# A change to a kernel

A Trainium2 kernel in raw Bass. Each change is traced through the code before it is run; then its result is given, and at the end why.

## The inputs

From the reference program:

~~~python
kernel_name = 'mk_xattn_ffn_d2_seqx_r8_e7f5ba'
~~~

The reference program's inputs, by name, type and shape:

~~~text
x: float32 [16, 128, 256]
ctx_2048: float32 [16, 128, 256]
mask_Bx1x2048_fk1: float32 [16, 1, 256]
L0_xattn_ssm_kernel: float32 [16, 256]
L0_xattn_D: float32 [16]
L0_ffn_gate_w: float32 [1024, 256]
L0_ffn_gate_b: float32 [1024]
L0_ffn_val_w: float32 [1024, 256]
L0_ffn_val_b: float32 [1024]
L0_ffn_out_w: float32 [256, 1024]
L0_ffn_out_b: float32 [256]
L1_xattn_Wq: float32 [128, 128]
L1_xattn_bq: float32 [128]
L1_xattn_Wk: float32 [128, 128]
L1_xattn_bk: float32 [128]
L1_xattn_Wv: float32 [128, 128]
L1_xattn_bv: float32 [128]
L1_ffn_Wc: float32 [512, 256]
L1_ffn_temperature: float32 []
L1_ffn_genes: float32 [512, 32]
L1_ffn_Wd: float32 [256, 32]
L1_ffn_Wu: float32 [256, 32]
L1_ffn_norm_w: float32 [256]
L1_ffn_scale: float32 []
~~~

## The kernel

This version passes the check below. Parts that the changes do not touch are left out, as marked.

~~~python
from contextlib import ExitStack
import concourse.bass as bass
from concourse import mybir
F32 = mybir.dt.float32
BF16 = mybir.dt.bfloat16
U32 = mybir.dt.uint32
ALU = mybir.AluOpType
ACT = mybir.ActivationFunctionType
AX = mybir.AxisListType
P = 128
MAGIC = 12582912.0
LN_EPS = 1e-5
# ... lines 13 to 16 left out
def split3(eng, whole, rest, parts):
    eng.tensor_copy(parts[0], whole)
    eng.drain()
    eng.tensor_tensor(rest, whole, parts[0], ALU.subtract)
    eng.drain()
    eng.tensor_copy(parts[1], rest)
    eng.drain()
    eng.tensor_tensor(parts[2], rest, parts[1], ALU.subtract)
def build(nc, a, out):
    B, C, L = a["x"].shape
    H, HD = a["ssm"].shape[0], C // a["ssm"].shape[0]
    HID = a["gate_w"].shape[0]
    G, GD = a["genes"].shape
    KL, KH, KG = L // P, HID // P, G // P
    QK_SCALE = 1.0 / float(HD) ** 0.5
    TERM_Q, TERM_K = (0, 0, 0, 1, 1, 2), (0, 1, 2, 0, 1, 0)
    NT = len(TERM_Q)
    ROWS, GRP = 2 * HD * NT, H // 2
    ROW_MASK, ROW_MAX = ROWS, ROWS + NT
    K_MAX, K_ALL = ROWS + NT, ROWS + NT + 6
    assert C == P and L == 2 * P and HD == 8 and K_ALL <= P
    scr_toep = nc.dram_tensor("scr_toep", [H, P + L], F32, kind="Internal").ap()
    scr_toeps = nc.dram_tensor("scr_toeps", [H, P, L], F32, kind="Internal").ap()
# ... lines 40 to 42 left out
    scr_o = nc.dram_tensor("scr_o", [2, H, HD + 1, L], F32, kind="Internal").ap()
    scr_r = nc.dram_tensor("scr_r", [2, H, L], F32, kind="Internal").ap()
    with ExitStack() as ctx:
        def sb(name, shape, dt=F32):
            return ctx.enter_context(nc.sbuf_tensor(name, shape, dt))
        def sem(name):
            return ctx.enter_context(nc.semaphore(name))
        banks = [ctx.enter_context(nc.psum_tensor(f"bank{i}", [P, 512], F32)) for i in range(8)]
        ident = sb("ident", [P, P])
        ident16 = sb("ident16", [P, P], BF16)
        half_neg = sb("half_neg", [P, 16])
        wgvT = sb("wgvT", [P, KL, 2 * HID], BF16)
        woT = sb("woT", [P, KH, L], BF16)
        wqkvT = sb("wqkvT", [P, 3, P])
        wcT = sb("wcT", [P, KL, G])
# ... lines 58 to 67 left out
        mask_cols = sb("mask_cols", [P, B, KL])
        yT = sb("yT", [P, KL, B, C])
# ... lines 70 to 76 left out
        toep_row = sb("toep_row", [H, P + L])
        d_col = sb("d_col", [H, 1])
# ... lines 79 to 84 left out
        one_rows = sb("one_rows", [6, H, L], BF16)
# ... lines 86 to 88 left out
        cT = sb("cT", [P, KL, B, C])
        qT = sb("qT", [P, KL, B, C])
        toep = [sb(f"toep{k}", [P, L]) for k in range(2)]
        kv = [sb(f"kv{k}", [P, KL * B, HD, HD]) for k in range(2)]
        x_all = yT[:].rearrange("p s b c -> p (s b c)").rearrange("p (b l) -> p b l", l=L)
        ctx_all = [kv[k][:].rearrange("p s j i -> p (s j i)").rearrange("p (b l) -> p b l", l=L) for k in range(2)]
        prod = w_raw[:].rearrange("p a n -> p (a n)")[:, 0:KL * B * HD * HD].rearrange(
# ... lines 96 to 114 left out
        y_in = sb("y_in", [P, KL, P])
# ... lines 116 to 118 left out
        xqT = inside("qT", [P, KL, P], BF16)
# ... lines 120 to 136 left out
        v_aug = [sb(f"v_aug{k}", [P, KL, H, 32]) for k in range(2)]
        QS = [inside("w_raw", [P, GRP, L], BF16) for k in range(2)]
# ... lines 139 to 146 stand in the diff
        o_den = inside("kv0", [P, L])
# ... lines 148 to 154 left out
        xrT = inside("kv0", [P, KL, P])
# ... lines 156 to 168 left out
        def s(name):
            if name not in made:
                made[name] = ctx.enter_context(nc.semaphore(name))
            return made[name]
# ... lines 173 to 177 left out
        bank16 = [b[:].bitcast(BF16) for b in banks]
# ... lines 179 to 185 stand in the diff
            sp.sem_inc(s("qk_parts_free"), 1)
# ... lines 187 to 189 left out
            halves = (slice(0, B // 2), slice(B // 2, B))
# ... lines 191 to 214 left out
            for k in range(2):
                sp.dma_start(toep[k][:], scr_toeps[k]).then_inc(s(f"toep{k}_loaded"), 16)
            for h in range(H):
# ... lines 218 to 229 left out
            with sp.Fori(0, H // 2 - 1) as i:
                for k in range(2):
                    sp.wait_ge(s(f"toep{k}_free"), 1)
                    sp.sem_inc(s(f"toep{k}_free"), -1)
                    sp.dma_start(toep[k][:], scr_toeps[2 * i + 2 + k]).then_inc(s(f"toep{k}_loaded"), 16)
# ... lines 235 to 245 left out
            for run in (3, 2, 1):
                terms = slice(first, first + run)
# ... lines 248 to 251 left out
            for k in range(2):
                sp.dma_start(KS[k][ROW_MAX:ROW_MAX + 6, :, :], one_rows[:]).then_inc(s("ks_ones_in"), 16)
# ... lines 254 to 275 left out
            def write_qk_parts(k):
# ... lines 277 to 279 left out
                for run in (3, 2, 1):
                    terms = slice(first, first + run)
# ... lines 282 to 285 left out
            def write_attention(k):
# ... lines 287 to 293 stand in the diff
                sp.sem_inc(s("o_written"), -64)
                sp.sem_inc(s("o_quad_free"), 1)
                at = k * H * (HD + 1) * L + HD * L
                sp.dma_start(den32[:], bass.AP(scr_o.tensor, at, [[(HD + 1) * L, H], [32, L // 32], [1, 32]])
# ... lines 298 to 300 left out
                sp.dma_start(o_nat[:], scr_o[k, :, 0:HD, :]).then_inc(s("o_nat_loaded"), 16)
            def load_stacked_qk(b, k):
# ... lines 303 to 308 left out
                sp.dma_start(QS[k][ROW_MASK:ROW_MASK + NT, :, :],
                             bass.AP(scr_mask.tensor, at, [[L, NT], [0, GRP], [1, L]])).then_inc(s("qs_loaded"), 16)
                sp.dma_start(KS[k][ROW_MASK:ROW_MASK + NT, :, :],
                             bass.AP(scr_mask.tensor, at + NT * L, [[L, NT], [0, H], [1, L]])).then_inc(s("qs_loaded"), 16)
                stacked = "(g c) t l -> (c t) g l"
                sp.dma_start(QS[k][0:ROWS, :, :], scr_q[k].rearrange(stacked, g=GRP)).then_inc(s("qs_loaded"), 16)
                for j in range(2):
                    rows = slice(ROWS // 2 * j, ROWS // 2 * (j + 1))
                    sp.dma_start(KS[k][rows, :, :].rearrange("r (g j) l -> r g j l", j=2)[:, :, j, :],
                                 scr_k[k].rearrange(stacked, g=GRP)[rows]).then_inc(s("qs_loaded"), 16)
            def spread_inverses(k):
# ... lines 320 to 322 left out
                sp.wait_ge(s("den_written"), 16)
# ... lines 324 to 333 stand in the diff
                sp.dma_start(out[b], res[:]).then_inc(s("res_out"), 16)
# ... lines 335 to 340 left out
            load_stacked_qk(0, 0)
# ... lines 342 to 403 stand in the diff
            spread_inverses(1)
# ... lines 405 to 409 left out
        def _(pool):
            pool.memset(ident[:], 0.0)
            pool.memset(ident16[:], 0.0)
# ... lines 413 to 420 left out
            for m in (ident, ident16):
# ... lines 422 to 424 left out
            pool.affine_select(out=rows[:, :, 0, :], in_=rows[:, :, 0, :], compare_op=ALU.is_ge, fill=0.0, base=2,
                               pattern=[[0, GRP], [0, L]], channel_multiplier=-1)
            pool.affine_select(out=rows[:, :, 1, :], in_=rows[:, :, 1, :], compare_op=ALU.is_ge, fill=0.0, base=-3,
                               pattern=[[0, GRP], [0, L]], channel_multiplier=1)
# ... lines 429 to 452 left out
            split3(pool, aug[:], aug_rest[:], [aug_parts[:, :, n, :] for n in range(3)])
# ... lines 454 to 465 left out
            split3(pool, bias_nat[:], bias_nat[:], [bias_parts[:, n] for n in range(3)])
# ... lines 467 to 469 left out
            with pool.Fori(0, H // 2) as i:
                for k in range(2):
# ... lines 472 to 474 left out
                    shape = [P, KL * B, HD, HD]
# ... lines 476 to 526 left out
            def split_qk():
# ... lines 528 to 532 left out
                split3(pool, qk[:], qk_rest[:], [qk_parts[:, n, :, :] for n in range(3)])
# ... lines 534 to 558 left out
            def final_sum(k):
                pool.wait_ge(s("up_ready"), 1)
                pool.sem_inc(s("up_ready"), -1)
                pool.wait_ge(s("res_out"), 16)
# ... lines 563 to 573 stand in the diff
            normalise_x1(1)
# ... lines 575 to 582 left out
            normalise_x2(1)
            scale_parts(0)
# ... lines 585 to 600 stand in the diff
            rms_of_xn3(0)
# ... lines 602 to 610 stand in the diff
                normalise_x3(1)
                rms_of_xn3(1)
# ... lines 613 to 622 stand in the diff
                normalise_x3(0)
                rms_of_xn3(0)
# ... lines 625 to 634 stand in the diff
            normalise_x3(1)
# ... lines 636 to 658 stand in the diff
            rms_of_xn3(0)
# ... lines 660 to 669 left out
        def _(act):
# ... lines 671 to 678 left out
            act.dma_start(scr_toeps, bass.AP(scr_toep.tensor, P, [[P + L, H], [-1, P], [1, L]])).then_inc(
# ... lines 680 to 685 left out
            def sequence(dst, n):
                act.wait_ge(s(f"x_T{n % 2}_ready"), 1)
                act.sem_inc(s(f"x_T{n % 2}_ready"), -1)
                act.activation(dst[:, :, 2 * n:2 * n + 2, :].rearrange("p s b c -> p b s c"),
                               banks[6 + n % 2][:].rearrange("p (b s c) -> p b s c", b=2, c=C), ACT.Copy
# ... lines 691 to 693 left out
            for n in range(3):
                for half in range(2):
                    act.wait_ge(s("w_T_ready"), 1)
                    act.sem_inc(s("w_T_ready"), -1)
                    src = bank16[2 * n + half][:, :].rearrange("p (k c) -> p k c", c=P)
                    if n < 2:
                        for dk in range(KL):
                            dst = wgvT[:, dk, HID * n + 512 * half:HID * n + 512 * (half + 1)]
                            act.activation(dst.rearrange("p (k c) -> p k c", c=P), src[:, 4 * dk:4 * dk + 4, :], ACT.Copy)
                    else:
                        dst = woT[:, 4 * half:4 * half + 4, :].rearrange("p k (o c) -> p (k o) c", c=P)
                        act.activation(dst, src, ACT.Copy)
# ... lines 706 to 709 left out
            act.activation(wqkvT[:].rearrange("p n c -> p (n c)"), banks[0][:, 0:3 * P], ACT.Copy)
            act.activation(mask_cols[:].rearrange("p b k -> p (b k)"), banks[0][:, 3 * P:3 * P + KL * B], ACT.Copy)
            for dk in range(KL):
                act.activation(wcT[:, dk, :], banks[1 + dk][:], ACT.Copy)
            act.wait_ge(s("clear_act"), 1)
            act.sem_inc(s("clear_act"), -1)
            act.activation(wduT[0:GD, :], banks[3][0:GD, :], ACT.Copy)
# ... lines 717 to 724 left out
            def collect(q):
# ... lines 726 to 730 left out
                act.activation(o_quad[:, q, :], O[:, 0:L], ACT.Copy).then_inc(s("o_bank_free"), 1)
# ... lines 732 to 744 left out
            def copy_xqT():
                act.wait_ge(s("banks56_filled"), 1)
                act.sem_inc(s("banks56_filled"), -1)
                act.activation(xqT[:].rearrange("p k t -> p (k t)"), X5[:, 0:L], ACT.Copy, bias=-MAGIC).then_inc(
                    s("banks56_copied"), 1)
            def copy_xrT():
                act.wait_ge(s("bank7_filled"), 1)
                act.sem_inc(s("bank7_filled"), -1)
                act.activation(xrT[:].rearrange("p k t -> p (k t)"), X7[:, 0:L], ACT.Copy).then_inc(s("bank7_copied"), 1)
            def copy_s6T():
                act.wait_ge(s("banks56_filled"), 1)
                act.sem_inc(s("banks56_filled"), -1)
                act.activation(s6T[:], bank16[5][:, 0:P], ACT.Copy).then_inc(s("banks56_copied"), 1)
            def copy_logits(k):
                act.wait_ge(s("bank7_filled"), 1)
                act.sem_inc(s("bank7_filled"), -1)
                act.activation(logits[k][:], X7[:], ACT.Copy).then_inc(s("logits_ready"), 1)
                act.drain().then_inc(s("bank7_free"), 1)
            def quantise_hidden():
                act.wait_ge(s("sh_ready"), 1)
                act.sem_inc(s("sh_ready"), -1)
                for half in range(2):
                    cols = slice(512 * half, 512 * (half + 1))
                    act.activation(hid[:, cols], hid[:, cols], ACT.Copy, scale=col(SH), bias=MAGIC).then_inc(s("hq_ready"), 1)
# ... lines 769 to 773 left out
            def copy_hidden_T():
                for half, bank in enumerate((X5, X6)):
                    act.wait_ge(s("banks56_filled"), 1)
                    act.sem_inc(s("banks56_filled"), -1)
                    act.activation(hqT[:, 4 * half:4 * half + 4, :].rearrange("p k t -> p (k t)"), bank[:], ACT.Copy,
# ... lines 779 to 783 left out
            def copy_wT():
                act.wait_ge(s("gene_bank_filled"), 1)
                act.sem_inc(s("gene_bank_filled"), -1)
                act.activation(wT[:].rearrange("p k t -> p (k t)"), X7[:], ACT.Copy).then_inc(s("gene_bank_copied"), 1)
            def copy_exprT():
                act.wait_ge(s("gene_bank_filled"), 1)
                act.sem_inc(s("gene_bank_filled"), -1)
                act.activation(exprT[:], X7[:, 0:P], ACT.Copy).then_inc(s("gene_bank_copied"), 1)
            def tanh_down():
                act.wait_ge(s("gene_bank_filled"), 1)
                act.sem_inc(s("gene_bank_filled"), -1)
# ... lines 795 to 804 stand in the diff
            tanh_gate(0, 0)
# ... lines 806 to 814 left out
            copy_xqT()
# ... lines 816 to 824 stand in the diff
            exps(4, 5)
# ... lines 826 to 833 left out
            exps(12, 13)
# ... lines 835 to 843 stand in the diff
            exps(4, 5)
# ... lines 845 to 855 left out
            collect(2)
# ... lines 857 to 865 stand in the diff
                exps(2, 3)
# ... lines 867 to 879 left out
                exps(14, 15)
# ... lines 881 to 892 stand in the diff
                exps(4, 5)
# ... lines 894 to 905 left out
                exps(14, 15)
# ... lines 907 to 918 stand in the diff
            exps(4, 5)
# ... lines 920 to 931 left out
            exps(14, 15)
# ... lines 933 to 944 stand in the diff
            square_xn3()
# ... lines 946 to 953 left out
            exps(14, 15)
# ... lines 955 to 964 stand in the diff
            square_xn3()
# ... lines 966 to 974 left out
# ... lines 975 to 984 stand in the diff
# ... lines 985 to 1012 left out
        def _(pe):
# ... lines 1014 to 1019 left out
            def sequence(src, n, of_x):
                pe.wait_ge(s(f"seq_T{n % 2}_taken"), 1)
                pe.sem_inc(s(f"seq_T{n % 2}_taken"), -1)
                for b in range(2):
                    for sh in range(KL):
                        at = (KL * b + sh) * P
                        mm = pe.transpose(banks[6 + n % 2][:, at:at + P], src[:, b, sh * P:(sh + 1) * P], ident[:])
                mm.then_inc(s(f"x_T{n % 2}_ready") if of_x else s(f"ctx_T{n % 2}_ready"), 1)
# ... lines 1028 to 1031 left out
            for n in range(3):
                pe.wait_ge(s("w_int_ready"), 1)
                pe.sem_inc(s("w_int_ready"), -1)
                for half in range(2):
                    for m in range(8):
# ... lines 1037 to 1040 left out
                        mm = pe.transpose(bank16[2 * n + half][:, m * P:(m + 1) * P], w_int[n][:, at:at + P], ident16[:])
                    mm.then_inc(s("w_T_ready"), 1)
# ... lines 1043 to 1056 left out
            pe.transpose(banks[0][:, 3 * P:3 * P + KL * B], mask_nat[:], ident[0:KL * B, 0:KL * B])
            for dk in range(KL):
                for k in range(KG):
                    pe.transpose(banks[1 + dk][:, k * P:(k + 1) * P], wc_raw[:, k, dk * P:(dk + 1) * P], ident[:])
            for n in range(2):
                for k in range(2):
                    mm = pe.transpose(banks[3][0:GD, (2 * n + k) * P:(2 * n + k + 1) * P], wdu_raw[:, n, k, :], ident[:])
            mm.then_inc(s("small_T_ready"), 1)
# ... lines 1065 to 1069 left out
            def operands(k):
                pe.wait_ge(s(f"toep{k}_loaded"), 16)
                pe.sem_inc(s(f"toep{k}_loaded"), -16)
# ... lines 1073 to 1076 left out
            def convolve(k, last):
                rhs = kv[k][:].rearrange("p (s b) j i -> p s (b j i)", b=B)
                for lh in range(KL):
                    for bh in range(2):
                        cols = slice(512 * bh, 512 * (bh + 1))
                        for sh in range(lh + 1):
                            mm = pe.matmul(banks[4 * k + 2 * lh + bh][:], toep[k][:, (lh - sh) * P:(lh - sh + 1) * P],
                                           rhs[:, sh, cols], start=(sh == 0), stop=(sh == lh))
                mm.then_inc(s(f"conv{k}_ready"), 1)
# ... lines 1086 to 1090 left out
            with pe.Fori(0, H // 4 - 1) as i:
# ... lines 1092 to 1102 left out
            def maxima(k, *ns):
                for h in ns:
                    pe.wait_ge(s(f"max{h % 2}_free"), 1)
                    pe.sem_inc(s(f"max{h % 2}_free"), -1)
                    for th in range(KL):
                        mm = pe.matmul(M[h % 2][:, th * L:(th + 1) * L], QS[k][0:K_MAX, h // 2, th * P:(th + 1) * P],
                                       KS[k][0:K_MAX, h, :], start=True, stop=True)
                    mm.then_inc(s(f"max{h % 2}_ready"), 1)
# ... lines 1111 to 1116 stand in the diff
                    for sh in range(KL):
                        mm = pe.matmul(SC[n % 2][:, sh * L:(sh + 1) * L], KS[k][0:K_ALL, h, sh * P:(sh + 1) * P],
                                       QS[k][0:K_ALL, h // 2, :], start=True, stop=True)
                    mm.then_inc(s(f"scores{n % 2}_ready"), 1)
            def values(k, q):
                pe.wait_ge(s("o_bank_free"), 1)
                pe.sem_inc(s("o_bank_free"), -1)
                for sh in range(KL):
                    for jj in range(4):
                        mm = pe.matmul(O[32 * jj:32 * jj + 32, 0:L], v_aug[k][:, sh, heads[4 * q + jj], :],
                                       probs[(4 * q + jj) % 8][:, sh * L:(sh + 1) * L], start=(sh == 0), stop=(sh == 1))
                mm.then_inc(s("o_bank_ready"), 1)
            def gates(half):
                for n, bank in enumerate((X5, X6)):
# ... lines 1131 to 1140 left out
                    for k in range(KL):
# ... lines 1142 to 1144 left out
            def transpose_y():
# ... lines 1146 to 1149 left out
                for sh in range(KL):
                    mm = pe.transpose(X7[:, sh * P:(sh + 1) * P], y_in[:, sh, :], ident[:])
                mm.then_inc(s("y_T_ready"), 1)
# ... lines 1153 to 1164 left out
                pe.matmul(X6[:, 0:L], wqkvT[:, 0, :], xn2[:], start=True, stop=True).then_inc(s("qk_bank_ready"), 1)
# ... lines 1166 to 1173 stand in the diff
                pe.sem_inc(s("xq_ready"), -1)
                pe.wait_ge(s("bank5_free"), 1)
                pe.sem_inc(s("bank5_free"), -1)
                for n in range(KL):
                    mm = pe.transpose(X5[:, n * P:(n + 1) * P], xq[k][:, n * P:(n + 1) * P], ident[:])
                mm.then_inc(s("banks56_filled"), 1)
            def transpose_s6(k):
# ... lines 1181 to 1184 left out
                pe.transpose(bank16[5][:, 0:P], s6[k][:], ident16[:]).then_inc(s("banks56_filled"), 1)
            def transpose_xr(k):
# ... lines 1187 to 1190 left out
                for n in range(KL):
                    mm = pe.transpose(X7[:, n * P:(n + 1) * P], xr[k][:, n * P:(n + 1) * P], ident[:])
                mm.then_inc(s("bank7_filled"), 1)
# ... lines 1194 to 1197 left out
            def logits_product():
                pe.wait_ge(s("bank7_copied"), 1)
                pe.sem_inc(s("bank7_copied"), -1)
                for k in range(KL):
                    mm = pe.matmul(X7[:], xrT[:, k, :], wcT[:, k, :], start=(k == 0), stop=(k == KL - 1))
                mm.then_inc(s("bank7_filled"), 1)
            def transpose_hidden():
# ... lines 1205 to 1208 left out
                for half, bank in enumerate((X5, X6)):
                    pe.wait_ge(s("hq_ready"), 1)
                    pe.sem_inc(s("hq_ready"), -1)
                    for m in range(4):
                        n = 4 * half + m
                        mm = pe.transpose(bank[:, m * P:(m + 1) * P], hid[:, n * P:(n + 1) * P], ident[:])
                    mm.then_inc(s("banks56_filled"), 1)
            def ffn_product():
                for half in range(2):
                    pe.wait_ge(s("banks56_copied"), 1)
                    pe.sem_inc(s("banks56_copied"), -1)
                    for k in range(KH // 2 * half, KH // 2 * (half + 1)):
                        mm = pe.matmul(X5[:, 0:L], hqT[:, k, :], woT[:, k, :], start=(k == 0), stop=(k == KH - 1))
                mm.then_inc(s("ffn_ready"), 1)
# ... lines 1223 to 1229 left out
            def project_v():
                pe.wait_ge(s("bank7_free"), 1)
                pe.sem_inc(s("bank7_free"), -1)
                for sh in range(KL):
                    mm = pe.matmul(X7[:, sh * P:(sh + 1) * P], ctx_m[:, sh * P:(sh + 1) * P], wqkvT[:, 2, :],
                                   start=True, stop=True)
                mm.then_inc(s("v_bank_ready"), 1)
                pe.drain().then_inc(s("ctx_m_free"), 1)
            def transpose_weights():
# ... lines 1239 to 1242 left out
                for k in range(KG):
                    mm = pe.transpose(X7[:, k * P:(k + 1) * P], w_top[:, k * P:(k + 1) * P], ident[:])
                mm.then_inc(s("gene_bank_filled"), 1)
            def expressed():
                pe.wait_ge(s("gene_bank_copied"), 1)
                pe.sem_inc(s("gene_bank_copied"), -1)
                for k in range(KG):
                    mm = pe.matmul(X7[:, 0:P], genes[:, k, :], wT[:, k, :], start=(k == 0), stop=(k == KG - 1))
                mm.then_inc(s("gene_bank_filled"), 1)
            def down_up():
# ... lines 1253 to 1266 stand in the diff
            transpose_s6(0)
# ... lines 1268 to 1289 left out
            gates0()
# ... lines 1291 to 1303 stand in the diff
            maxima(1, 1)
# ... lines 1305 to 1326 left out
            values(0, 2)
# ... lines 1328 to 1340 stand in the diff
            maxima(0, 1)
# ... lines 1342 to 1364 left out
            values(1, 2)
# ... lines 1366 to 1371 stand in the diff
            ffn_product()
# ... lines 1373 to 1379 stand in the diff
                first_maxima(1)
# ... lines 1381 to 1406 left out
                scores(0, 14, 15)
# ... lines 1408 to 1413 stand in the diff
                maxima(1, 10, 11)
                transpose_weights()
                expressed()
# ... lines 1417 to 1423 stand in the diff
                maxima(0, 1)
# ... lines 1425 to 1449 left out
                scores(1, 14, 15)
# ... lines 1451 to 1456 stand in the diff
                maxima(0, 10, 11)
                transpose_weights()
                expressed()
# ... lines 1460 to 1466 stand in the diff
            maxima(1, 1)
# ... lines 1468 to 1490 left out
            scores(0, 14, 15)
# ... lines 1492 to 1497 stand in the diff
            maxima(1, 10, 11)
            transpose_weights()
            expressed()
# ... lines 1501 to 1507 stand in the diff
            first_scores(1)
# ... lines 1509 to 1526 left out
            scores(1, 14, 15)
# ... lines 1528 to 1533 stand in the diff
            expressed()
# ... lines 1535 to 1541 stand in the diff
            maxima(1, 2)
# ... lines 1543 to 1558 left out
            values(0, 2)
# ... lines 1560 to 1565 stand in the diff
            expressed()
# ... lines 1567 to 1573 stand in the diff
            values(1, 0)
# ... lines 1575 to 1596 left out
        def _(dve):
            for name in ("conv0_free", "conv1_free", "x_b_free", "mask_b_free", "tanh_free",
                         "max0_free", "max1_free"):
# ... lines 1600 to 1611 left out
            for n in range(B // 2):
                for b in (2 * n, 2 * n + 1):
                    mm = dve.tensor_scalar(x_all[:, b, :], x_all[:, b, :], mv_all[:, b, 0:1], rstd_all[:, b:b + 1],
                                           ALU.subtract, ALU.mult)
                mm.then_inc(s("xn_ready"), 1)
# ... lines 1617 to 1635 left out
            with dve.Fori(0, H // 4) as i:
                for n in range(4):
# ... lines 1638 to 1641 left out
                    for lh in range(KL):
                        for bh in range(2):
                            r = slice(lh * B + bh * (B // 2), lh * B + (bh + 1) * (B // 2))
# ... lines 1645 to 1655 left out
            dve.wait_ge(s("mask32_in"), 16 * H)
            dve.sem_inc(s("mask32_in"), -(16 * H))
# ... lines 1658 to 1664 left out
            def maxima(*ns):
                for h in ns:
                    dve.wait_ge(s(f"max{h % 2}_ready"), 1)
                    dve.sem_inc(s(f"max{h % 2}_ready"), -1)
                    dve.tensor_reduce(neg_max[:, :, h:h + 1], M[h % 2][:].rearrange("p (t s) -> p t s", s=L), AX.X,
                                      ALU.max, negate=True).then_inc(s(f"max{h % 2}_free"), 1)
# ... lines 1671 to 1753 left out
            def value_operand(b, k):
# ... lines 1755 to 1758 left out
                for sh in range(KL):
                    mm = dve.scalar_tensor_tensor(v_aug[k][:, sh, :, 0:HD], bv[:].rearrange("p (h d) -> p h d", d=HD),
# ... lines 1761 to 1763 left out
                mm.then_inc(s("bank7_free"), 1)
                dve.drain().then_inc(s("v_aug_ready"), 1)
            def inverse_denominators(b):
                dve.wait_ge(s("den_loaded"), 16)
                dve.sem_inc(s("den_loaded"), -16)
# ... lines 1769 to 1776 stand in the diff
                dve.sem_inc(s("dx_ready"), -1)
# ... lines 1778 to 1798 left out
            bias_and_mask_qk()
# ... lines 1800 to 1806 stand in the diff
            maxima(8, 9)
            value_operand(1, 1)
# ... lines 1809 to 1822 stand in the diff
            maxima(8, 9)
            value_operand(2, 0)
            second_sum(1)
            maxima(10, 11)
# ... lines 1827 to 1833 stand in the diff
            bias_and_mask_qk()
# ... lines 1835 to 1841 stand in the diff
            maxima(8, 9)
            value_operand(3, 1)
            second_sum(0)
            maxima(10, 11)
# ... lines 1846 to 1852 stand in the diff
                topk_round()
# ... lines 1854 to 1857 left out
                maxima(4, 5)
# ... lines 1859 to 1865 stand in the diff
                top_weights()
# ... lines 1867 to 1869 left out
                maxima(10, 11)
# ... lines 1871 to 1877 stand in the diff
                topk_round()
# ... lines 1879 to 1882 left out
                maxima(4, 5)
# ... lines 1884 to 1890 stand in the diff
                top_weights()
# ... lines 1892 to 1894 left out
                maxima(10, 11)
# ... lines 1896 to 1902 stand in the diff
            topk_round()
# ... lines 1904 to 1906 left out
            bias_and_mask_qk()
# ... lines 1908 to 1914 stand in the diff
            maxima(8, 9)
            value_operand(14, 0)
            second_sum(1)
            maxima(10, 11)
# ... lines 1919 to 1925 stand in the diff
            topk_round()
            maxima(0, 1)
            statistics_x3(0)
            maxima(2, 3)
# ... lines 1930 to 1936 stand in the diff
            maxima(10, 11)
# ... lines 1938 to 1944 stand in the diff
            topk_round()
            maxima(0, 1)
            statistics_x3(1)
# ... lines 1948 to 1961 stand in the diff
            topk_round()
# ... lines 1963 to 2004 left out
~~~

## The check

Each version is built for the chip and then run in the instruction-level simulator with its race detector on. The run must end, and the outputs must be finite and agree with the reference within bounds. A version can fail by a data race, a semaphore race, a deadlock, NaN or inf, wrong values, a read of memory that it has not written, or a refusal by the build. The simulator fills memory that was never written with NaN and refuses most reads of bytes that still belong to an earlier tile.

## Change 1, to the kernel above

~~~diff
--- before.py
+++ after.py
@@ -139,8 +139,8 @@
         KS = [sb(f"KS{k}", [P, H, L], BF16) for k in range(2)]
         neg_max = sb("neg_max", [P, KL, H])
         nm_rest = sb("nm_rest", [P, KL, H])
-        nm_parts = sb("nm_parts", [P, KL, 2, 3, GRP], BF16)
-        nm_rows = sb("nm_rows", [6 * GRP, L], BF16)
+        nm_parts = sb("nm_parts", [P, 2, KL, 2, 3, GRP // 2], BF16)
+        nm_rows = [sb(f"nm_rows{hf}", [3 * GRP, L], BF16) for hf in range(2)]
         probs = [inside("cT", [P, L * KL]) for k in range(8)]
         o_quad = inside("kv0", [P, 4, L])
         o_nat = inside("kv0", [P, L])
@@ -179,7 +179,7 @@
         M, SC, O, X5, X6, X7 = banks[0:2], banks[2:4], banks[4], banks[5], banks[6], banks[7]
         x2_all = yT
         LEAD = 6
-        heads = [4 * jj + q for q in range(4) for jj in range(4)]
+        heads = list(range(H))
         block = ctx.enter_context(nc.Block())
         @block.sync
         def _(sp):
@@ -287,7 +287,7 @@
                 sp.wait_ge(s("o_quad_ready"), 1)
                 sp.sem_inc(s("o_quad_ready"), -1)
                 for jj in range(4):
-                    sp.dma_start(scr_o[k, 4 * jj:4 * jj + 4].rearrange("q d l -> d q l"),
+                    sp.dma_start(scr_o[k].rearrange("(q j) d l -> j d q l", j=4)[jj],
                                  o_quad[32 * jj:32 * jj + HD + 1, :, :]).then_inc(s("o_written"), 16)
             def load_attention(k):
                 sp.wait_ge(s("o_written"), 64)
@@ -324,10 +324,11 @@
                 sp.sem_inc(s("den_written"), -16)
                 sp.dma_start(o_den[:], bass.AP(scr_r.tensor, k * H * L, [[L, H], [0, HD], [1, L]])
                              ).then_inc(s("o_nat_loaded"), 16)
-            def load_max_rows(k):
+            def load_max_rows(k, hf):
+                groups = slice(GRP // 2 * hf, GRP // 2 * (hf + 1))
                 sp.wait_ge(s("nm_rows_ready"), 1)
                 sp.sem_inc(s("nm_rows_ready"), -1)
-                sp.dma_start(QS[k][ROW_MAX:ROW_MAX + 6, :, :], nm_rows[:]).then_inc(s("max_rows_loaded"), 16)
+                sp.dma_start(QS[k][ROW_MAX:ROW_MAX + 6, groups, :], nm_rows[hf][:]).then_inc(s(f"max_rows{hf}_loaded"), 16)
             def write_result(b):
                 sp.wait_ge(s("res_ready"), 1)
                 sp.sem_inc(s("res_ready"), -1)
@@ -342,62 +343,70 @@
             load_x(3)
             load_context(2)
             write_qk_parts(1)
+            load_max_rows(0, 0)
             load_stacked_qk(1, 1)
-            load_max_rows(0)
+            load_max_rows(0, 1)
             load_x(4)
             load_context(3)
             write_attention(0)
             write_qk_parts(0)
+            load_max_rows(1, 0)
             load_attention(0)
             load_stacked_qk(2, 0)
             spread_inverses(0)
-            load_max_rows(1)
+            load_max_rows(1, 1)
             load_x(5)
             load_context(4)
             write_attention(1)
             write_qk_parts(1)
+            load_max_rows(0, 0)
             load_attention(1)
             load_stacked_qk(3, 1)
             spread_inverses(1)
-            load_max_rows(0)
+            load_max_rows(0, 1)
             with sp.Fori(0, (B - LEAD) // 2) as i:
                 load_x(2 * i + 6)
                 load_context(2 * i + 5)
                 write_attention(0)
                 write_qk_parts(0)
+                load_max_rows(1, 0)
                 load_attention(0)
                 load_stacked_qk(2 * i + 4, 0)
                 spread_inverses(0)
-                load_max_rows(1)
+                load_max_rows(1, 1)
                 write_result(2 * i)
                 load_x(2 * i + 7)
                 load_context(2 * i + 6)
                 write_attention(1)
                 write_qk_parts(1)
+                load_max_rows(0, 0)
                 load_attention(1)
                 load_stacked_qk(2 * i + 5, 1)
                 spread_inverses(1)
-                load_max_rows(0)
+                load_max_rows(0, 1)
                 write_result(2 * i + 1)
             load_context(15)
             write_attention(0)
             write_qk_parts(0)
+            load_max_rows(1, 0)
             load_attention(0)
             load_stacked_qk(14, 0)
             spread_inverses(0)
-            load_max_rows(1)
+            load_max_rows(1, 1)
             write_result(10)
             write_attention(1)
             write_qk_parts(1)
+            load_max_rows(0, 0)
             load_attention(1)
             load_stacked_qk(15, 1)
             spread_inverses(1)
-            load_max_rows(0)
+            load_max_rows(0, 1)
             write_result(11)
             write_attention(0)
+            load_max_rows(1, 0)
             load_attention(0)
             spread_inverses(0)
-            load_max_rows(1)
+            load_max_rows(1, 1)
             write_result(12)
             write_attention(1)
             load_attention(1)
@@ -563,11 +572,13 @@
                 pool.sem_inc(s("res_out"), -16)
                 pool.tensor_tensor(res[:], dxu[:], x3[k][:], ALU.add)
                 pool.drain().then_inc(s("res_ready"), 1)
-            def split_maxima():
+            def split_maxima(hf):
+                hs = slice(H // 2 * hf, H // 2 * (hf + 1))
                 pool.wait_ge(s("neg_max_ready"), 1)
                 pool.sem_inc(s("neg_max_ready"), -1)
-                split3(pool, neg_max[:].rearrange("p t (g j) -> p t j g", j=2),
-                       nm_rest[:].rearrange("p t (g j) -> p t j g", j=2), [nm_parts[:, :, :, n, :] for n in range(3)])
+                split3(pool, neg_max[:, :, hs].rearrange("p t (g j) -> p t j g", j=2),
+                       nm_rest[:, :, hs].rearrange("p t (g j) -> p t j g", j=2),
+                       [nm_parts[:, hf, :, :, n, :] for n in range(3)])
                 pool.drain().then_inc(s("nm_parts_ready"), 1)
             normalise_x1(0)
             scale_parts(0)
@@ -585,16 +596,18 @@
             normalise_x1(1)
             split_qk()
             mask_context()
+            split_maxima(0)
             output_scale()
             normalise_x2(2)
-            split_maxima()
+            split_maxima(1)
             scale_parts(1)
             normalise_x1(0)
             split_qk()
             mask_context()
+            split_maxima(0)
             output_scale()
             normalise_x2(3)
-            split_maxima()
+            split_maxima(1)
             scale_parts(0)
             add_attention(0, 0)
             normalise_x3(0)
@@ -602,9 +615,10 @@
             normalise_x1(1)
             split_qk()
             mask_context()
+            split_maxima(0)
             output_scale()
             normalise_x2(4)
-            split_maxima()
+            split_maxima(1)
             scale_parts(1)
             with pool.Fori(0, (B - LEAD) // 2) as i:
                 add_attention(2 * i + 1, 1)
@@ -613,10 +627,11 @@
                 normalise_x1(0)
                 split_qk()
                 mask_context()
+                split_maxima(0)
                 output_scale()
                 normalise_x2(2 * i + 5)
                 down_times_xr(0)
-                split_maxima()
+                split_maxima(1)
                 final_sum(0)
                 scale_parts(0)
                 add_attention(2 * i + 2, 0)
@@ -625,10 +640,11 @@
                 normalise_x1(1)
                 split_qk()
                 mask_context()
+                split_maxima(0)
                 output_scale()
                 normalise_x2(2 * i + 6)
                 down_times_xr(1)
-                split_maxima()
+                split_maxima(1)
                 final_sum(1)
                 scale_parts(1)
             add_attention(11, 1)
@@ -636,23 +652,26 @@
             rms_of_xn3(1)
             split_qk()
             mask_context()
+            split_maxima(0)
             output_scale()
             normalise_x2(15)
             down_times_xr(0)
-            split_maxima()
+            split_maxima(1)
             final_sum(0)
             add_attention(12, 0)
             normalise_x3(0)
             rms_of_xn3(0)
             split_qk()
+            split_maxima(0)
             down_times_xr(1)
-            split_maxima()
+            split_maxima(1)
             final_sum(1)
             add_attention(13, 1)
             normalise_x3(1)
             rms_of_xn3(1)
+            split_maxima(0)
             down_times_xr(0)
-            split_maxima()
+            split_maxima(1)
             final_sum(0)
             add_attention(14, 0)
             normalise_x3(0)
@@ -795,10 +814,10 @@
                 act.wait_ge(s("rs_ready"), 1)
                 act.sem_inc(s("rs_ready"), -1)
                 act.activation(down[:], X7[:, 0:L], ACT.Tanh, scale=col(RS)).then_inc(s("down_ready"), 1)
-            def copy_max_rows():
+            def copy_max_rows(hf):
                 act.wait_ge(s("nm_T_ready"), 1)
                 act.sem_inc(s("nm_T_ready"), -1)
-                act.activation(nm_rows[:], bank16[0][0:6 * GRP, 0:L], ACT.Copy).then_inc(s("max0_free"), 1)
+                act.activation(nm_rows[hf][:], bank16[0][0:3 * GRP, 0:L], ACT.Copy).then_inc(s("max0_free"), 1)
                 act.drain().then_inc(s("nm_rows_ready"), 1)
             copy_xqT()
             copy_s6T()
@@ -816,9 +835,10 @@
             copy_s6T()
             tanh_gate(0, 0)
             tanh_gate(0, 1)
+            copy_max_rows(0)
             quantise_hidden()
             copy_hidden_T()
-            copy_max_rows()
+            copy_max_rows(1)
             copy_xqT()
             exps(0, 1)
             exps(2, 3)
@@ -835,9 +855,10 @@
             collect(2)
             exps(14, 15)
             finish_attention()
+            copy_max_rows(0)
             quantise_hidden()
             copy_hidden_T()
-            copy_max_rows()
+            copy_max_rows(1)
             copy_xqT()
             exps(0, 1)
             exps(2, 3)
@@ -857,9 +878,10 @@
             exps(14, 15)
             copy_logits(0)
             finish_attention()
+            copy_max_rows(0)
             quantise_hidden()
             copy_hidden_T()
-            copy_max_rows()
+            copy_max_rows(1)
             with act.Fori(0, (B - LEAD) // 2) as i:
                 copy_xqT()
                 exps(0, 1)
@@ -881,12 +903,13 @@
                 exp_logits(0)
                 copy_logits(1)
                 finish_attention()
+                copy_max_rows(0)
                 quantise_hidden()
                 copy_hidden_T()
                 copy_wT()
                 copy_exprT()
                 tanh_down()
-                copy_max_rows()
+                copy_max_rows(1)
                 copy_xqT()
                 exps(0, 1)
                 exps(2, 3)
@@ -907,12 +930,13 @@
                 exp_logits(1)
                 copy_logits(0)
                 finish_attention()
+                copy_max_rows(0)
                 quantise_hidden()
                 copy_hidden_T()
                 copy_wT()
                 copy_exprT()
                 tanh_down()
-                copy_max_rows()
+                copy_max_rows(1)
             copy_xqT()
             exps(0, 1)
             exps(2, 3)
@@ -933,12 +957,13 @@
             exp_logits(0)
             copy_logits(1)
             finish_attention()
+            copy_max_rows(0)
             quantise_hidden()
             copy_hidden_T()
             copy_wT()
             copy_exprT()
             tanh_down()
-            copy_max_rows()
+            copy_max_rows(1)
             exps(0, 1)
             exps(2, 3)
             exps(4, 5)
@@ -955,10 +980,11 @@
             exp_logits(1)
             copy_logits(0)
             finish_attention()
+            copy_max_rows(0)
             copy_wT()
             copy_exprT()
             tanh_down()
-            copy_max_rows()
+            copy_max_rows(1)
             exps(0, 1)
             exps(2, 3)
             exps(4, 5)
@@ -975,10 +1001,11 @@
             exp_logits(0)
             copy_logits(1)
             finish_attention()
+            copy_max_rows(0)
             copy_wT()
             copy_exprT()
             tanh_down()
-            copy_max_rows()
+            copy_max_rows(1)
             exps(0, 1)
             exps(2, 3)
             exps(4, 5)
@@ -1111,6 +1138,9 @@
             def scores(k, *ns):
                 for n in ns:
                     h = heads[n]
+                    if n == 8:
+                        pe.wait_ge(s("max_rows1_loaded"), 16)
+                        pe.sem_inc(s("max_rows1_loaded"), -16)
                     if n >= 2:
                         pe.wait_ge(s(f"scores{n % 2}_free"), 1)
                         pe.sem_inc(s(f"scores{n % 2}_free"), -1)
@@ -1166,8 +1196,8 @@
             def first_scores(k):
                 pe.wait_ge(s("v_aug_ready"), 1)
                 pe.sem_inc(s("v_aug_ready"), -1)
-                pe.wait_ge(s("max_rows_loaded"), 16)
-                pe.sem_inc(s("max_rows_loaded"), -16)
+                pe.wait_ge(s("max_rows0_loaded"), 16)
+                pe.sem_inc(s("max_rows0_loaded"), -16)
                 scores(k, 0)
             def transpose_xq(k):
                 pe.wait_ge(s("xq_ready"), 1)
@@ -1253,14 +1283,14 @@
                 pe.wait_ge(s("gene_bank_copied"), 1)
                 pe.sem_inc(s("gene_bank_copied"), -1)
                 pe.matmul(X7[:], exprT[:], wduT[:], start=True, stop=True).then_inc(s("gene_bank_filled"), 1)
-            def transpose_maxima():
+            def transpose_maxima(hf):
                 pe.wait_ge(s("nm_parts_ready"), 1)
                 pe.sem_inc(s("nm_parts_ready"), -1)
                 pe.wait_ge(s("max0_free"), 1)
                 pe.sem_inc(s("max0_free"), -1)
                 for th in range(KL):
-                    mm = pe.transpose(bank16[0][0:6 * GRP, th * P:(th + 1) * P],
-                                      nm_parts[:, th].rearrange("p j n g -> p (j n g)"), ident16[:])
+                    mm = pe.transpose(bank16[0][0:3 * GRP, th * P:(th + 1) * P],
+                                      nm_parts[:, hf, th].rearrange("p j n g -> p (j n g)"), ident16[:])
                 mm.then_inc(s("nm_T_ready"), 1)
             transpose_y()
             transpose_xq(0)
@@ -1291,13 +1321,14 @@
             maxima(0, 6, 7)
             gates(1)
             project_v()
+            transpose_maxima(0)
             maxima(0, 8, 9)
             transpose_hidden()
             ffn_product()
             maxima(0, 10, 11)
             maxima(0, 12, 13)
             maxima(0, 14, 15)
-            transpose_maxima()
+            transpose_maxima(1)
             transpose_xq(1)
             project_qk()
             first_maxima(1)
@@ -1328,13 +1359,14 @@
             scores(0, 14, 15)
             last_values(0)
             project_v()
+            transpose_maxima(0)
             maxima(1, 8, 9)
             transpose_hidden()
             ffn_product()
             maxima(1, 10, 11)
             maxima(1, 12, 13)
             maxima(1, 14, 15)
-            transpose_maxima()
+            transpose_maxima(1)
             transpose_xq(0)
             project_qk()
             first_maxima(0)
@@ -1366,6 +1398,7 @@
             scores(1, 14, 15)
             logits_product()
             last_values(1)
+            transpose_maxima(0)
             maxima(0, 8, 9)
             project_v()
             transpose_hidden()
@@ -1373,7 +1406,7 @@
             maxima(0, 10, 11)
             maxima(0, 12, 13)
             maxima(0, 14, 15)
-            transpose_maxima()
+            transpose_maxima(1)
             with pe.Fori(0, (B - LEAD) // 2) as i:
                 transpose_xq(1)
                 project_qk()
@@ -1408,6 +1441,7 @@
                 logits_product()
                 last_values(0)
                 project_v()
+                transpose_maxima(0)
                 maxima(1, 8, 9)
                 transpose_hidden()
                 ffn_product()
@@ -1417,7 +1451,7 @@
                 maxima(1, 12, 13)
                 down_up()
                 maxima(1, 14, 15)
-                transpose_maxima()
+                transpose_maxima(1)
                 transpose_xq(0)
                 project_qk()
                 first_maxima(0)
@@ -1451,6 +1485,7 @@
                 logits_product()
                 last_values(1)
                 project_v()
+                transpose_maxima(0)
                 maxima(0, 8, 9)
                 transpose_hidden()
                 ffn_product()
@@ -1460,7 +1495,7 @@
                 maxima(0, 12, 13)
                 down_up()
                 maxima(0, 14, 15)
-                transpose_maxima()
+                transpose_maxima(1)
             transpose_xq(1)
             project_qk()
             first_maxima(1)
@@ -1492,6 +1527,7 @@
             logits_product()
             last_values(0)
             project_v()
+            transpose_maxima(0)
             maxima(1, 8, 9)
             transpose_hidden()
             ffn_product()
@@ -1501,7 +1537,7 @@
             maxima(1, 12)
             down_up()
             maxima(1, 13, 14, 15)
-            transpose_maxima()
+            transpose_maxima(1)
             project_qk()
             first_maxima(0)
             maxima(0, 1)
@@ -1528,6 +1564,7 @@
             logits_product()
             last_values(1)
             project_v()
+            transpose_maxima(0)
             maxima(0, 8, 9)
             maxima(0, 10, 11)
             transpose_weights()
@@ -1535,7 +1572,7 @@
             maxima(0, 12, 13)
             down_up()
             maxima(0, 14, 15)
-            transpose_maxima()
+            transpose_maxima(1)
             first_maxima(1)
             maxima(1, 1)
             first_scores(0)
@@ -1560,6 +1597,7 @@
             scores(0, 14, 15)
             logits_product()
             last_values(0)
+            transpose_maxima(0)
             maxima(1, 8, 9)
             maxima(1, 10, 11)
             transpose_weights()
@@ -1567,7 +1605,7 @@
             maxima(1, 12, 13)
             down_up()
             maxima(1, 14, 15)
-            transpose_maxima()
+            transpose_maxima(1)
             first_scores(1)
             scores(1, 1, 2)
             scores(1, 3, 4, 5)
@@ -1769,8 +1807,8 @@
                 dve.reciprocal(den32[:], den32[:])
                 dve.drain()
                 dve.tensor_tensor(den32[:], den32[:], mask32_all[:, b, :], ALU.mult).then_inc(s("den_ready"), 1)
-            def last_maximum():
-                maxima(15)
+            def half_maxima(h):
+                maxima(h)
                 dve.drain().then_inc(s("neg_max_ready"), 1)
             def down_times_up():
                 dve.wait_ge(s("dx_ready"), 1)
@@ -1800,7 +1838,8 @@
             maxima(4, 5)
             first_sum(1)
             gate_times_value(0)
-            maxima(6, 7)
+            maxima(6)
+            half_maxima(7)
             gate_times_value(1)
             quantise_x(1)
             hidden_scales(0)
@@ -1809,14 +1848,15 @@
             second_sum(0)
             maxima(10, 11)
             maxima(12, 13, 14)
-            last_maximum()
+            half_maxima(15)
             maxima(0, 1)
             maxima(2, 3)
             bias_and_mask_qk()
             maxima(4, 5)
             first_sum(0)
             gate_times_value(0)
-            maxima(6, 7)
+            maxima(6)
+            half_maxima(7)
             gate_times_value(1)
             quantise_x(0)
             hidden_scales(1)
@@ -1827,7 +1867,7 @@
             maxima(12, 13)
             inverse_denominators(0)
             maxima(14)
-            last_maximum()
+            half_maxima(15)
             maxima(0, 1)
             statistics_x3(0)
             maxima(2, 3)
@@ -1835,7 +1875,8 @@
             maxima(4, 5)
             first_sum(1)
             gate_times_value(0)
-            maxima(6, 7)
+            maxima(6)
+            half_maxima(7)
             gate_times_value(1)
             quantise_x(1)
             hidden_scales(0)
@@ -1846,7 +1887,7 @@
             maxima(12, 13)
             inverse_denominators(1)
             maxima(14)
-            last_maximum()
+            half_maxima(15)
             with dve.Fori(0, (B - LEAD) // 2) as i:
                 top_first(0)
                 top_next()
@@ -1859,7 +1900,8 @@
                 topk_round()
                 first_sum(0)
                 gate_times_value(0)
-                maxima(6, 7)
+                maxima(6)
+                half_maxima(7)
                 quantise_x(0)
                 gate_times_value(1)
                 hidden_scales(1)
@@ -1871,7 +1913,7 @@
                 maxima(12, 13)
                 inverse_denominators(2 * i + 2)
                 maxima(14)
-                last_maximum()
+                half_maxima(15)
                 down_times_up()
                 top_first(1)
                 top_next()
@@ -1884,7 +1926,8 @@
                 topk_round()
                 first_sum(1)
                 gate_times_value(0)
-                maxima(6, 7)
+                maxima(6)
+                half_maxima(7)
                 quantise_x(1)
                 gate_times_value(1)
                 hidden_scales(0)
@@ -1896,7 +1939,7 @@
                 maxima(12, 13)
                 inverse_denominators(2 * i + 3)
                 maxima(14)
-                last_maximum()
+                half_maxima(15)
                 down_times_up()
             top_first(0)
             top_next()
@@ -1908,7 +1951,8 @@
             maxima(4, 5)
             topk_round()
             gate_times_value(0)
-            maxima(6, 7)
+            maxima(6)
+            half_maxima(7)
             gate_times_value(1)
             hidden_scales(1)
             top_weights()
@@ -1919,7 +1963,7 @@
             maxima(12, 13)
             inverse_denominators(12)
             maxima(14)
-            last_maximum()
+            half_maxima(15)
             down_times_up()
             top_first(1)
             top_next()
@@ -1930,7 +1974,8 @@
             bias_and_mask_qk()
             maxima(4, 5)
             topk_round()
-            maxima(6, 7)
+            maxima(6)
+            half_maxima(7)
             top_weights()
             maxima(8, 9)
             value_operand(15, 1)
@@ -1938,7 +1983,7 @@
             maxima(12, 13)
             inverse_denominators(13)
             maxima(14)
-            last_maximum()
+            half_maxima(15)
             down_times_up()
             top_first(0)
             top_next()
@@ -1948,14 +1993,15 @@
             maxima(2, 3)
             maxima(4, 5)
             topk_round()
-            maxima(6, 7)
+            maxima(6)
+            half_maxima(7)
             top_weights()
             maxima(8, 9)
             maxima(10, 11)
             maxima(12, 13)
             inverse_denominators(14)
             maxima(14)
-            last_maximum()
+            half_maxima(15)
             down_times_up()
             top_first(1)
             top_next()
~~~

### Trace

1. Hunks, in order.
   - `nm_parts` becomes [P, 2, KL, 2, 3, 4]; `nm_rows` becomes two [24, 256] BF16 tensors.
   - `heads` becomes 0..15 in order; `write_attention` writes `scr_o` at head 4q+jj.
   - `load_max_rows(k, hf)` writes groups 4hf..4hf+3 of `QS[k]` and uses `max_rows{hf}_loaded`. SP places the first half after `write_qk_parts`, or after `write_attention(0)` near the end.
   - Pool: `split_maxima(hf)`, twice per batch (`neg_max`, `nm_rest`, `nm_parts`).
   - ACT: `copy_max_rows(hf)` reads bank 0, rows 0:24.
   - PE: `scores` waits for `max_rows1_loaded` at n == 8, `first_scores` for `max_rows0_loaded`; `transpose_maxima(hf)` goes before heads 8, 9 and after head 15.
   - DVE: `half_maxima(7)` and `half_maxima(15)` raise `neg_max_ready`.

2. Shapes and layout. H=16, GRP=8, KL=2. `neg_max[:, :, hs]` rearranged is [128,2,2,4]; `nm_parts[:, hf, :, :, n, :]` is [128,2,2,4]. They agree. `nm_parts[:, hf, th]` flattens to 2·3·4 = 24 columns, and the transpose output is `bank16[0][0:3 * GRP, ...]`, 24 rows. Row = (j·3+n)·4+g. The DMA destination is 6 partitions by 4 groups by 256, the source 24 by 256, in the same (j n)(g) order. Head 9 has hf=1, local index 1, g=0, j=1; it lands in group 4, and `scores` reads `h // 2` = 4. Correct. `nm_parts` stays at 192 bytes per partition, and `nm_rows` grows from 512 to 1024 bytes. The full space total cannot be formed because many allocations are left out; growth is 512 bytes.

3. Does the head permutation agree everywhere? `values(k, q)` takes `heads[4 * q + jj]` = 4q+jj into partitions 32jj, with `probs[(4q+jj) % 8]`, produced by scores n=4q+jj on head n. ACT `collect` stores `o_quad[:, q, :]`. The DMA `scr_o[k].rearrange("(q j) d l -> j d q l", j=4)[jj]` is [9,4,256] and names head 4q+jj. The source is [9,4,256]. For jj=3, q=2: head 11 on both sides. The four writes are disjoint, and `load_attention` still waits for 64. Denominators and values are then read in natural head order. Closed.

4. Does a score read a maximum row that has not arrived? Scores n=0..7 use heads 0..7, groups 0..3, behind `max_rows0_loaded` in `first_scores`. At n=8, before the matmul, PE waits for `max_rows1_loaded` ≥ 16. Heads 8..15 use groups 4..7. The second DMA may land while PE reads groups 0..3: same partitions 102..107, but separate 512-byte runs. `maxima` reads only rows 0:102, so the early DMA into 102..107 does not touch them. Each semaphore rises once by 16 per batch and is taken once.

5. Can the early `QS[k]` write hit scores of the batch two earlier? Those scores precede this batch's `maxima(k, ...)` on PE, and the Trainium skill states that matmuls complete in program order. The chain PE transpose, `nm_T_ready`, ACT copy, `nm_rows_ready`, SP DMA orders the write after them. Closed.

6. Bank 0. DVE raises `max0_free` after head 6; `transpose_maxima(0)` takes it and writes bank 0; ACT reads and raises it again; `maxima` head 8 takes that. Head 7 uses bank 1, so DVE reading head 7 does not meet the transpose. After head 14 the same happens, and the next head 0 takes ACT's increment. The value never passes 1, since every raise needs a PE product issued after the preceding take. The Trainium skill says a collision needs the same bank and quadrant; here none overlap.

7. `neg_max` reuse: can DVE overwrite while Pool reads? DVE's head 8 reduction waits for `max0_ready`, issued by PE after `transpose_maxima(0)`, which waited for `nm_parts_ready`, raised by Pool's drain. Head 9 follows on DVE. For the next batch, `first_maxima` follows `transpose_maxima(1)`. Ordered. `nm_parts[:, 0]` is rewritten only after head 7 of the next batch, which PE computes after the old transpose. `drain` after `maxima(7)` on DVE covers heads 0..7.

8. `nm_rows[0]` reuse: PE takes `max_rows0_loaded` in `first_scores` before it issues the next `transpose_maxima(0)`, which ACT waits on. `nm_rows[1]` is covered by the n == 8 wait. Closed.

9. Could `nm_rows_ready` reach 2? In batch 0, ACT may finish half 1 while SP is still held earlier; no printed DVE line there waits on SP after `load_max_rows(0, 0)`. Does the wrong increment meet a wait? Both come from ACT drains in ACT's strict FIFO. SP's first wait for 1 cannot be met before half 0 is complete, and after -1 the second wait needs the second raise. Values 0,1,0,1 or 0,1,2,1 both give the right data. `hq_ready` has the same shape: two ACT raises, two PE takes of 1. In later batches `inverse_denominators` waits for `den_loaded`, whose DMA SP issues after the half-0 load, so the value stays at 1. `neg_max_ready` cannot reach 2, because head 15 follows the first transpose.

10. Deadlock: first batch. Pool runs `mask_context`, then waits for head 7. DVE reaches head 7 after `gate_times_value(0)`, which needs gates and ACT's first tanh. PE then does `gates(1)`, `project_v`, `transpose_maxima(0)`. ACT does both `tanh_gate` calls before `copy_max_rows(0)`, then `quantise_hidden`, whose `sh_ready` comes from DVE's `hidden_scales`, placed before `maxima(8, 9)`. No cycle.

11. Deadlock: loop. ACT does `finish_attention`, then `copy_max_rows(0)`. PE does `last_values(0)`, `project_v`, `transpose_maxima(0)`. `project_v` needs bank 7, released by `copy_logits(1)` before ACT's copy. SP does `write_attention(0)`, `write_qk_parts(0)`, then waits for half 0; Pool's `split_qk` precedes its split. `load_attention(0)` then feeds DVE's `inverse_denominators`, before head 15. Half 1 follows `spread_inverses(0)`, and PE needs it only at n=8 of the next scores. The interiors of several helpers are left out, but no printed wait closes a cycle.

12. Tail. In the last split block Pool runs `rms_of_xn3(1)`, then `split_maxima(0)`; ACT's `square_xn3` precedes `finish_attention`. Pool's `final_sum` still follows `split_maxima(1)`, and SP's `write_result` follows half 1. Counts per half: SP 3+10+3 = 16; Pool, ACT, PE and DVE each 3+10+3 = 16. PE consumes 16 of each loaded semaphore. No residue.

13. Weighing. The riskiest new access is the score read of groups 4..7 against the second maximum-row DMA, closed by `pe.wait_ge(s("max_rows1_loaded"), 16)` at n == 8. The remaining doubts are hidden helper waits, 512 bytes of space, and how the detector treats `nm_rows_ready` reaching 2. The forecast is a pass.

Verdict before the run: it passes the check (chance of passing: 82 in 100).

### Result

The version deadlocked.

~~~text
DeadlockException: Deadlock detected!
simulate(): machine quiescent with 5 timeline(s) still parked — deadlock:
  Core 0: PE waits for PL, PL waits for PE.
  The program has branches, so an instruction said to be still to come may never run.
  Core 0: PE is stuck at I-3868 (EventSemaphore, just before kernel.py:1292): nm_parts_ready (Sem181) is 0 and must be >= 1. PL I-1117 (Drain, just before kernel.py:557) would add 1, but comes 12 instructions after I-1104, where PL is stuck; 11 more instructions would add to it.
  Core 0: PL is stuck at I-1104 (EventSemaphore, just before kernel.py:551): ctx_m_free (Sem173) is 0 and must be >= 1. PE I-3885 (Drain, just after kernel.py:1264) would add 1, but comes 13 instructions after I-3868, where PE is stuck; 4 more instructions would add to it.
  Core 0: ACT is stuck at I-2039 (EventSemaphore, just before kernel.py:820): nm_T_ready (Sem210) is 0 and must be >= 1. PE I-3872 (Matmult, kernel.py:1292) would add 1, but comes 3 instructions after I-3868, where PE is stuck; 11 more instructions would add to it.
  Core 0: SP is stuck at I-323 (EventSemaphore, just before kernel.py:331): nm_rows_ready (Sem141) is 0 and must be >= 1. ACT I-2041 (Drain, just before kernel.py:787) would add 1, but comes 2 instructions after I-2039, where ACT is stuck; 11 more instructions would add to it.
  Core 0: DVE is stuck at I-6167 (EventSemaphore, just before kernel.py:1707): max0_ready (Sem242) is 0 and must be >= 1. PE I-3876 (Matmult, kernel.py:1135) would add 1, but comes 6 instructions after I-3868, where PE is stuck; 43 more instructions would add to it.
~~~

## Trying a fix

PE waits in `transpose_maxima` for `nm_parts_ready`; Pool waits for `ctx_m_free`, raised by the drain in `project_v`. PE's raise plus 4 more leaves five `project_v` calls; Pool's raise plus 11 leaves twelve of sixteen splits. Both counts name the third block, before the loop. There the change put `transpose_maxima(0)` after `last_values(1)`, ahead of `maxima(0, 8, 9)` and `project_v()`. Pool runs `mask_context()` before `split_maxima(0)`, and likely takes `ctx_m_free` in it, so each engine waits for the other. ACT, SP and DVE wait behind them. One repair is to release `ctx_m` before PE waits for the split. Moving `project_v()` up does this and keeps the first half early; every other printed block with both calls already has this order.

~~~diff
--- before.py
+++ after.py
@@ -1399,7 +1399,7 @@
             logits_product()
             last_values(1)
+            project_v()
             transpose_maxima(0)
             maxima(0, 8, 9)
-            project_v()
             transpose_hidden()
             ffn_product()
~~~

PE releases `ctx_m` first, so Pool can finish `mask_context()` and split heads 0 to 7. `project_v` needs bank 7, which `copy_logits(0)` frees before ACT reaches `copy_max_rows(0)`; the loop's second half has this order already. No bank 7 user is crossed, and no count or allocation changes. A fault in the loop or tail may still have been hidden by this early stop, but their printed orders close no cycle. A pass is expected. Chance of passing: 88 in 100.

The patched version passed the check.

The pass confirms that releasing `ctx_m` before the half-0 transpose ends the deadlock; the patched version was not run on a chip. It cures the fault and keeps both halves of the change. It gives up the old place of `project_v()` after heads 8 and 9, so PE may now wait for bank 7 before them. In Pool, `split_maxima(0)` before `mask_context()` in this block may be another place. That `mask_context` takes `ctx_m_free` stays a guess at left-out lines.

## Why change 1 failed

The rule that decides the case comes from the code: a queue executes its waits in order, so two queues that each wait for the other's increment before making their own stop for ever.

Before the change, the only split of the maxima followed head 15. In each printed block with both calls, PE reached `transpose_maxima()` after `project_v()`, so Pool's earlier wait was already served.

A chip would hang as well (not run): the Trainium skill's page on debugging hangs lists an unsatisfiable set of semaphore waits as a cause.

The trace in hindsight. Steps 10 and 11 failed by what they left out. Step 11 traced "`last_values(0)`, `project_v`, `transpose_maxima(0)`" in the loop and concluded that "no printed wait closes a cycle". Step 10 did the same for the first block. Both orders hold for the blocks they traced, but neither step visited the PE block just before the loop, the one place where the diff puts `transpose_maxima(0)` ahead of `project_v()`.

The printed code could show the danger although the body of `mask_context` is left out. `project_v` reads the unindexed `ctx_m` and then raises `ctx_m_free`. The last `mask_context()` stands in the block with `normalise_x2(15)`; PE calls `project_v()` in that block and once more in the next. So each call likely fills `ctx_m` for the next block's product, and has to wait for the current block's `project_v`.

Step 12's equal counts are right, but equal totals say nothing about order. The patched version has the same totals and passes.

To carry over. When a new handshake is inserted into every copy of an unrolled schedule, compare its position with the neighbouring calls in each copy on both engines. Ask whether the producer first waits for something that the consumer issues only after the new wait, as `project_v` does here in one block alone.
